# A change to a kernel

A Trainium2 kernel in raw Bass. Each change is traced through the code before it is run; then its result is given, and at the end why.

## The inputs

From the reference program:

~~~python
kernel_name = 'mk_cond_resid_d4_seqx_r8_238b59'
~~~

The reference program's inputs, by name, type and shape:

~~~text
x: float32 [8, 128, 512]
itok_B_0_7: int32 [8]
itok_B_2_6: int32 [8]
itok_B_0_15: int32 [8]
itok_Bx16_0_63: int32 [8, 16]
itok_B_207_1644: int32 [8]
L0_cond_W: float32 [512, 512]
L0_cond_Wr: float32 [8, 512]
L0_cond_A: float32 [8, 16, 512]
L0_cond_B: float32 [8, 512, 16]
L1_cond_W_gate: float32 [1376, 512]
L1_cond_W_up: float32 [1376, 512]
L1_cond_W_down: float32 [512, 1376]
L1_cond_A_gate: float32 [1, 16, 16, 512]
L1_cond_B_gate: float32 [1, 16, 1376, 16]
L1_cond_A_up: float32 [1, 16, 16, 512]
L1_cond_B_up: float32 [1, 16, 1376, 16]
L1_cond_A_down: float32 [1, 16, 16, 1376]
L1_cond_B_down: float32 [1, 16, 512, 16]
L2_cond_weight: float32 [16, 512, 512]
L3_cond_Wq: float32 [4096, 512]
L3_cond_Wk: float32 [1024, 512]
L3_cond_Wv: float32 [1024, 512]
L3_cond_Wo: float32 [512, 4096]
L3_cond_q_norm_w: float32 [128]
L3_cond_k_norm_w: float32 [128]
L3_cond_k_cache: float32 [64, 32, 8, 128]
L3_cond_v_cache: float32 [64, 32, 8, 128]
~~~

## The kernel

This version passes the check below. Parts that the changes do not touch are left out, as marked.

~~~python
import math
from contextlib import ExitStack
import concourse.bass as bass
from concourse import mybir
ALU = mybir.AluOpType
ACT = mybir.ActivationFunctionType
AX = mybir.AxisListType
F32 = mybir.dt.float32
F32R = mybir.dt.float32r
F16 = mybir.dt.float16
BF16 = mybir.dt.bfloat16
I32 = mybir.dt.int32
P = 128
NB, T, D = 8, 128, 512
NT = NB * T
HALF = NT // 2
KD = D // P
E, R = 8, 16
# ... lines 19 to 21 left out
HK, REP, DH = 8, 4, 128
PAGE, NPAGE = 32, 16
CACHED = PAGE * NPAGE
KEYS = CACHED + T
KT = KEYS // P
HB = 2
BLOCKS = HK // HB
STEPS = BLOCKS * NB
GROUPS = STEPS * HB
# ... lines 31 to 38 left out
def build(nc, a, out, x3_dram, turn_dram):
    ds = bass.ds
# ... lines 41 to 67 left out
    kc = [kv.take(f"kc{i}", [P, NPAGE, HB, PAGE]) for i in range(2)]
    vc = [kv.take(f"vc{i}", [P, CACHED // P, HB * DH]) for i in range(2)]
# ... lines 70 to 84 left out
    ident = small.take("ident", [P, P])
# ... lines 86 to 91 left out
    ids = small.take("ids", [1, 2 * NB + NB * NPAGE], I32)
# ... lines 93 to 106 left out
    prob = [ar.take(f"prob{i}", [P, REP, KEYS]) for i in range(2)]
# ... lines 108 to 122 left out
    vn_h, vn_l = ([ov.take(f"vn_{n}{i}", [P, HB, DH], F32R) for i in range(2)] for n in "hl")
    ov = Region(r_xb, 16 * KB)
    k_h, k_l = ([ov.take(f"k_{n}{i}", [P, NPAGE, PAGE], F32R) for i in range(2)] for n in "hl")
    v_h, v_l = ([ov.take(f"v_{n}{i}", [P, CACHED // P, DH], F32R) for i in range(2)] for n in "hl")
# ... lines 127 to 161 left out
    x_sum = [y.take(f"x_sum{i}", [P, KD, T]) for i in range(2)]
    with ExitStack() as ctx:
        ps = ctx.enter_context(nc.psum_tensor("ps", [P, 8, 512], F32))
        s_ps = ps[:, 0:4, :].rearrange("p (s b) n -> p s (b n)", s=2)
        PT, OB, PJ = (4, 5), 6, 7
        def sem(name):
            return ctx.enter_context(nc.semaphore(name))
# ... lines 169 to 174 left out
        k_loaded, v_loaded = ([sem(f"{n}_loaded{i}") for i in range(2)] for n in "kv")
# ... lines 176 to 191 left out
        kc_high, kc_low, vc_high, vc_low = sem("kc_high"), sem("kc_low"), sem("vc_high"), sem("vc_low")
        vn_high, vn_low, q_low = sem("vn_high"), sem("vn_low"), sem("q_low")
        kv_projected, q_projected = sem("kv_projected"), sem("q_projected")
        squared, ms_ready, rstd_ready = sem("squared"), sem("ms_ready"), sem("rstd_ready")
        k_raw_ready, q_raw_ready, k_read, k_roped, q_sine, q_roped = sem("k_raw_ready"), sem("q_raw_ready"), sem("k_read"), sem("k_roped"), sem("q_sine"), sem("q_roped")
        q_cosine = sem("q_cosine")
        k_turned, k_taken, q_turned, q_taken = sem("k_turned"), sem("k_taken"), sem("q_turned"), sem("q_taken")
        scored, masked, exp_done, rden_ready, prob_ready = (
            sem("scored"), sem("masked"), sem("exp_done"), sem("rden_ready"), sem("prob_ready"))
        pt_full, pt_high, pt_low, pv_done = sem("pt_full"), sem("pt_high"), sem("pt_low"), sem("pv_done")
        o_taken, out_projected, out_added = sem("o_taken"), sem("out_projected"), sem("out_added")
        def wait(eng, s, v):
            if not (isinstance(v, int) and v <= 0):
                eng.wait_ge(s, v)
        def settle(eng, n):
            if not isinstance(n, int):
                eng.sem_inc(passed)
        def over_steps(eng, step):
            step(0, 0, False)
            step(1, 1, False)
            with eng.Fori(1, STEPS // 2 - 1) as c:
                step(2 * c, 0, False)
                step(2 * c + 1, 1, False)
            step(STEPS - 2, 0, False)
            step(STEPS - 1, 1, True)
        def over_hidden(eng, tile):
            tile(0, 0)
            tile(1, 1)
            with eng.Fori(1, FT // 2) as c:
# ... lines 221 to 223 left out
        def over_batches(eng, batch):
            batch(0, 0)
            batch(1, 1)
# ... lines 227 to 232 stand in the diff
            sp.dma_start(ids[:], a["ids"]).then_inc(rows_loaded, 16)
            sp.dma_start(xa[:], a["x"]).then_inc(x_loaded, 16)
            for dst, name in ((wr, "wr"), (a0, "a0"), (w0, "w0"), (b0, "b0")):
                sp.dma_start(dst[:], a[name]).then_inc(l0_loaded, 16)
            sp.wait_ge(rows_loaded, 16)
            for b in range(NB):
                row = sp.value_load(ids[0:1, b:b + 1], min_val=0, max_val=15)
                for name, dst in a_raw.items():
                    sp.dma_start(dst[:, b], a[name][ds(row, 1)].rearrange("o p k r -> (o p) k r")).then_inc(lora_loaded, 16)
                for dst, name in ((b_gate, "b_gate"), (b_up, "b_up"), (b_down, "b_down")):
                    sp.dma_start(dst[b * R:(b + 1) * R, :],
                                 a[name][ds(row, 1)].rearrange("o r f -> (o r) f")).then_inc(lora_loaded, 16)
            def load_gu(f, par):
                wait(sp, up_done, 2 * f - 2)
                sp.dma_start(w_gu[par][:], a["w_gu"][ds(f, 1)].rearrange("o p g k n -> (o p) g k n")
# ... lines 248 to 254 left out
            with sp.Fori(1, FT // 2) as c:
# ... lines 256 to 264 left out
            def load_w2(b, par):
                wait(sp, l2_out, b - 1)
                sp.wait_ge(rows_loaded, 16)
# ... lines 268 to 276 stand in the diff
            def load_step(m, par):
                wait(sp, q_projected, 2 * m - 2)
                settle(sp, m)
                wait(sp, q_roped, 2 * m - 2)
                settle(sp, m)
# ... lines 282 to 300 stand in the diff
                sp.wait_ge(w3_loaded, 48 * k)
                wait(sp, out_projected, 16 * (k - 1))
                load_w3(k)
                with sp.Fori(4 * (k - 1) + 1, 4 * k + 1 if k < BLOCKS - 1 else STEPS // 2) as c:
                    load_step(2 * c, 0)
                    load_step(2 * c + 1, 1)
            sp.wait_ge(out_added, GROUPS)
# ... lines 308 to 310 left out
        def _(pool):
# ... lines 312 to 323 left out
            pool.memset(ident[:], 0.0).then_inc(pool_step, 1)
            pool.wait_ge(pool_step, 1)
            pool.affine_select(out=ident[:], in_=ident[:], compare_op=ALU.not_equal, fill=1.0, base=0,
# ... lines 327 to 332 left out
            def b_slices(f, par):
                wait(pool, up_done, 2 * f - 2)
                pool.tensor_copy(b_now[par][:, 0], b_gate[:, ds(f * P, P)])
                pool.tensor_copy(b_now[par][:, 1], b_up[:, ds(f * P, P)]).then_inc(slice_ready, 1)
# ... lines 337 to 342 left out
            def rstd_k(m):
                pool.wait_ge(squared, 10 * m + 2)
                wait(pool, rstd_ready, 3 * m)
                settle(pool, m)
                pool.tensor_scalar(ms[:, 0:HB], ss_k[:], 1.0 / DH, EPS, ALU.mult, ALU.add).then_inc(ms_ready, 1)
                pool.wait_ge(ms_ready, 5 * m + 1)
                pool.tensor_tensor(rs_k[:], ms[:, 0:HB], neghalf[:, 0:HB], ALU.pow).then_inc(rstd_ready, 1)
            def rstd_q(m, s):
                pool.wait_ge(squared, 10 * m + 6 + 4 * s)
                pool.wait_ge(rstd_ready, 3 * m + 1 + s)
                if s == 0 or not isinstance(m, int) or m > 0:
                    wait(pool, masked, 8 * m + 4 * s - 4)
                settle(pool, m)
                pool.tensor_scalar(ms[:], ss_q[:, s], 1.0, DH * EPS, ALU.mult, ALU.add).then_inc(ms_ready, 1)
                pool.wait_ge(ms_ready, 5 * m + 2 + 2 * s)
                pool.tensor_tensor(ms[:], ms[:], neghalf[:], ALU.pow).then_inc(ms_ready, 1)
                pool.wait_ge(ms_ready, 5 * m + 3 + 2 * s)
                settle(pool, m)
                pool.tensor_scalar(rs_q[:, s], ms[:], -1.0, 1.0, ALU.mult, ALU.mult).then_inc(rstd_ready, 1)
            def sine_q(m, par, s):
                pool.wait_ge(q_raw_ready, 2 * m + s + 1)
                wait(pool, q_roped, 2 * m + s)
                settle(pool, m)
                pool.tensor_tensor(part_s[:], q_raw[:], turn[par][:, 1:2, :].to_broadcast([P, REP, DH]), ALU.mult
                                   ).then_inc(q_sine, 1)
            def scale_probs(j, s, h):
                pool.wait_ge(rden_ready, 4 * j + h + 1)
                settle(pool, j)
                pool.tensor_scalar(prob[s][:, h], prob[s][:, h], rden[:, s, h:h + 1], 1.0, ALU.mult, ALU.mult
                                   ).then_inc(prob_ready, 1)
            def low_k(m, par, s):
                pool.wait_ge(kc_high, 2 * m + s + 1)
                wait(pool, scored, 8 * m + 4 * s - 4)
                pool.tensor_tensor(k_l[s][:], kc[par][:, :, s, :], k_h[s][:].bitcast(F32), ALU.subtract).then_inc(kc_low, 1)
            def low_v(m, par, s):
                pool.wait_ge(vc_high, 2 * m + s + 1)
                wait(pool, pv_done, KT * (2 * m + s - 1))
                pool.tensor_tensor(v_l[s][:], vc[par][:, :, s * DH:(s + 1) * DH], v_h[s][:].bitcast(F32), ALU.subtract
# ... lines 381 to 414 stand in the diff
            pe.wait_ge(x_loaded, 16)
            pe.wait_ge(l0_loaded, 64)
            for b in range(NB):
                for k in range(KD):
                    mm = pe.matmul(ps[:, 6, b * E:(b + 1) * E], xa[:, k, b * T:(b + 1) * T], wr[:, k],
                                   start=k == 0, stop=k == KD - 1)
            mm.then_inc(logits_ready, 1)
            for hf in range(2):
                for k in range(KD):
                    mm = pe.matmul(ps[:, hf], a0[:, k], xa[:, k, hf * HALF:(hf + 1) * HALF],
                                   start=k == 0, stop=k == KD - 1)
                mm.then_inc(h0_ready, 1)
            pe.wait_ge(gates_ready, 1)
            pe.wait_ge(consts_ready, 1)
            for hf in range(2):
                for b in range(4 * hf, 4 * hf + 4):
                    mm = pe.transpose(ps[:, 2 + hf, b % 4 * T:(b % 4 + 1) * T], gate_x[:, b], ident[:])
                mm.then_inc(gate_t, 1)
# ... lines 433 to 444 left out
            for w, bank in ((a_gate, 4), (a_up, 6)):
                for hf in range(2):
                    for k in range(KD):
                        mm = pe.matmul(ps[:, bank + hf], w[:, k], xb[:, k, hf * HALF:(hf + 1) * HALF],
                                       start=k == 0, stop=k == KD - 1)
                    mm.then_inc(t_full, 1)
# ... lines 451 to 464 left out
            for hf in range(2):
                for f in range(FT):
                    mm = pe.matmul(ps[:, 4 + hf], a_down[:, f], act[:, f, hf * HALF:(hf + 1) * HALF],
                                   start=f == 0, stop=f == FT - 1)
                mm.then_inc(td_full, 1)
# ... lines 470 to 481 left out
            def adapter(b, par):
                pe.wait_ge(w2_loaded[par], 16 * (b // 2 + 1))
                wait(pe, x3_summed, b - 1)
                for o in range(KD):
                    for k in range(KD):
                        mm = pe.matmul(ps[:, 4 + par, o * T:(o + 1) * T], w2[par][:, k, o * P:(o + 1) * P],
                                       xa[:, k, ds(b * T, T)], start=k == 0, stop=k == KD - 1)
                mm.then_inc(l2_out, 1)
            def turn_x(b, par):
                pe.wait_ge(x3_summed, b + 1)
                wait(pe, acc_ready, b - 1)
                for k in range(KD):
                    mm = pe.transpose(ps[:, 6 + par, k * P:(k + 1) * P], x_sum[par][:, k], ident[:])
                mm.then_inc(x3_turned, 1)
# ... lines 496 to 498 left out
            over_batches(pe, layer2)
            pe.wait_ge(acc_ready, NB)
            def project_kv(m, par):
# ... lines 502 to 535 stand in the diff
                    mm = pe.transpose(ps[:, PJ, h * T:(h + 1) * T], q_rot[:, h], ident[:])
                mm.then_inc(q_turned, 1)
            def score(j, m, par, s, h):
# ... lines 539 to 544 stand in the diff
                pe.matmul(to, q_h[s][:, h], k_h[s][:].rearrange("p j t -> p (j t)"), start=True, stop=False)
                pe.matmul(to, q_h[s][:, h], k_l[s][:].rearrange("p j t -> p (j t)"), start=False, stop=False)
                pe.matmul(to, q_l[s][:, h], k_h[s][:].rearrange("p j t -> p (j t)"), start=False, stop=True)
# ... lines 548 to 637 stand in the diff
                act_e.wait_ge(angle_ready, i + 1)
                act_e.activation(trig[:, i], red[:], ACT.Sin).then_inc(sin_ready, 1)
            act_e.wait_ge(tables_ready, 2)
# ... lines 641 to 654 left out
            def keep_x(b, par):
                act_e.wait_ge(x3_summed, b + 1)
                act_e.dma_start(x3_dram[ds(b, 1)].rearrange("o p k t -> (o p) k t"), x_sum[par][:]).then_inc(x3_stored[par], 16)
                act_e.wait_ge(x3_turned, b + 1)
                act_e.copy(acc[:, ds(b, 1), :].rearrange("p o n -> p (o n)"), ps[:, 6 + par]).then_inc(acc_ready, 1)
            over_batches(act_e, keep_x)
            def square(done, src, heads, dst):
                for h in range(heads):
                    wait(act_e, squared, done + h - 1)
# ... lines 664 to 670 stand in the diff
                act_e.wait_ge(k_raw_ready, m + 1)
                square(10 * m, k_raw, HB, ss_k[:])
            def take_raw_q(m, s):
                act_e.wait_ge(q_projected, 2 * m + s + 1)
                wait(act_e, q_roped, 2 * m + s)
                act_e.copy(q_raw[:], ps[:, PJ]).then_inc(q_raw_ready, 1)
            def square_q(m, s):
                act_e.wait_ge(q_raw_ready, 2 * m + s + 1)
                square(10 * m + 2 + 4 * s, q_raw, REP, ss_q[:, s])
            def take_k(m, par):
                act_e.wait_ge(k_turned, m + 1)
                wait(act_e, scored, 8 * m - 8)
                act_e.copy(k_new[par][:], ps[:, PJ, 0:HB * T]).then_inc(k_taken, 1)
            def take_q(m, s):
                act_e.wait_ge(q_turned, 2 * m + s + 1)
                wait(act_e, scored, 8 * m + 4 * s - 4)
                act_e.copy(q_h[s][:], ps[:, PJ])
                act_e.copy(q_t[s][:], ps[:, PJ]).then_inc(q_taken, 1)
            def exp_scores(j, s, h):
                act_e.wait_ge(masked, 4 * j + h + 1)
                if h == 0:
                    wait(act_e, pt_full, KT * (j - 1))
                act_e.activation(prob[s][:, h], s_ps[:, h % 2, 0:KEYS], ACT.Exp, bias=negmax[:, s, h:h + 1], scale=-1.0,
                                 accum_out=den[:, s, h:h + 1]).then_inc(exp_done, 1)
            def high_probs(i, s, t):
                act_e.wait_ge(pt_full, KT * i + t + 1)
                wait(act_e, pv_done, KT * i + t - 1)
                act_e.copy(pt_h[(s + t) % 2][:], ps[:, PT[(s + t) % 2]]).then_inc(pt_high, 1)
            def high_k(m, par, s):
                act_e.wait_ge(k_loaded[par], 16 * NPAGE * (m // 2 + 1))
                wait(act_e, scored, 8 * m + 4 * s - 4)
                act_e.copy(k_h[s][:], kc[par][:, :, s, :]).then_inc(kc_high, 1)
            def high_v(m, par, s):
                act_e.wait_ge(v_loaded[par], 16 * NPAGE * (m // 2 + 1))
                wait(act_e, pv_done, KT * (2 * m + s - 1))
# ... lines 706 to 763 stand in the diff
            count = [0]
            def link(ins):
# ... lines 766 to 802 left out
            for src, top, one in ((logit, top1, one1), (less, top2, one2)):
# ... lines 804 to 808 left out
                if one is one1:
# ... lines 810 to 827 left out
            for hf in range(2):
                for o in range(KD):
                    n = KD * hf + o
                    dve.wait_ge(l0_out, n + 1)
                    half = slice(hf * HALF, (hf + 1) * HALF)
                    dve.tensor_tensor(xb[:, o, half], xa[:, o, half], ps[:, 4 + n % 2], ALU.add).then_inc(x1_ready, 1)
            def own_rows(dst, bank, hf, done):
                dve.tensor_tensor(dst[:, hf * HALF:(hf + 1) * HALF].rearrange("p (b t) -> p b t", t=T),
                                  ps[:, bank].rearrange("p (b t) -> p b t", t=T),
                                  own[:, 4 * hf:4 * hf + 4].unsqueeze(2).to_broadcast([P, 4, T]), ALU.mult
# ... lines 838 to 842 left out
            def gated(f, par):
                for hf in range(2):
# ... lines 845 to 853 left out
                    dve.tensor_tensor(act[:, ds(f, 1), hf * HALF:(hf + 1) * HALF].rearrange("p o n -> p (o n)"),
# ... lines 855 to 859 left out
            for o in range(KD):
                for hf in range(2):
                    n = 2 * o + hf
                    dve.wait_ge(l1_out, n + 1)
                    half = slice(hf * HALF, (hf + 1) * HALF)
                    dve.tensor_tensor(xa[:, o, half], xb[:, o, half], ps[:, n % 4], ALU.add).then_inc(x2_ready, 1)
            dve.wait_ge(x2_ready, 2 * KD)
            def add_adapter(b, par):
# ... lines 868 to 870 left out
                dve.tensor_tensor(x_sum[par][:], xa[:, :, ds(b * T, T)],
                                  ps[:, 4 + par].rearrange("p (k t) -> p k t", t=T), ALU.add).then_inc(x3_summed, 1)
            over_batches(dve, add_adapter)
            def set_mask(m, par):
                dve.tensor_scalar(mask[par][:, 0:CACHED], iota[:], len_f[:, ds(m % NB, 1)], NEG, ALU.is_ge, ALU.mult
                                  ).then_inc(mask_ready, 1)
# ... lines 877 to 883 stand in the diff
                dve.wait_ge(q_taken, 2 * m + s + 1)
                wait(dve, scored, 8 * m + 4 * s - 4)
                dve.tensor_tensor(q_l[s][:], q_t[s][:], q_h[s][:].bitcast(F32), ALU.subtract).then_inc(q_low, 1)
            def rotate_k(m, par):
                dve.wait_ge(k_raw_ready, m + 1)
# ... lines 889 to 891 left out
                for h in range(HB):
                    for part, f in ((part_ck, 2), (part_sk, 3)):
                        last = dve.scalar_tensor_tensor(
                            out=part[:, h], in0=k_raw[:, h], scalar=rs_k[:, h:h + 1],
                            in1=turn[par][:, f], op0=ALU.mult, op1=ALU.mult)
                last.then_inc(k_read, 1)
# ... lines 898 to 909 stand in the diff
                dve.tensor_tensor(q_rot[:, :, 64:128], part_c[:, :, 64:128], part_s[:, :, 0:64], ALU.add).then_inc(q_roped, 1)
            def mask_scores(j, m, par, s, h):
                if h == 0:
                    dve.wait_ge(rstd_ready, 3 * m + 2 + s)
                if h == 0 and s == 0:
                    dve.wait_ge(mask_ready, m + 1)
                dve.wait_ge(scored, 4 * j + h + 1)
                settle(dve, j)
                x = s_ps[:, h % 2, 0:KEYS]
                dve.tensor_tensor_reduce(x, x, mask[par][:], rs_q[:, s, h:h + 1], 3.4e38, ALU.add, ALU.min,
                                         negmax[:, s, h:h + 1]).then_inc(masked, 1)
            def invert_sum(j, s, h):
                dve.wait_ge(exp_done, 4 * j + h + 1)
                dve.reciprocal(rden[:, s, h:h + 1], den[:, s, h:h + 1]).then_inc(rden_ready, 1)
            def low_probs(i, s, t):
                dve.wait_ge(pt_high, KT * i + t + 1)
                wait(dve, pv_done, KT * i + t - 1)
                x = (s + t) % 2
                dve.tensor_tensor(pt_l[x][:], ps[:, PT[x]], pt_h[x][:].bitcast(F32), ALU.subtract).then_inc(pt_low, 1)
            def take_o(i, s):
                dve.wait_ge(pv_done, KT * (i + 1))
                wait(dve, out_projected, i - 1)
                dve.tensor_copy(o_t[s][:], ps[:, OB]).then_inc(o_taken, 1)
            def add_out(i, b):
                dve.wait_ge(out_projected, i + 1)
                wait(dve, out_added, i)
                to = acc[:, ds(b, 1), :].rearrange("p o n -> p (o n)")
                dve.tensor_tensor(to, ps[:, PJ], to, ALU.add).then_inc(out_added, 1)
# ... lines 938 to 1003 stand in the diff
    import numpy as np
    import concourse.bacc as bacc
    from concourse.bass_utils import run_bass_kernel_spmd
    g = {n: np.asarray(v) for n, v in inputs.items()}
    def pieces(w):
        return w.T.reshape(KD, P, -1).transpose(1, 0, 2)
# ... lines 1010 to 1015 left out
    kvw = [np.stack([pieces(g[f"L3_cond_W{n}"][k * HB * DH:(k + 1) * HB * DH]) for k in range(BLOCKS)]) for n in "kv"]
    arrays = {
# ... lines 1018 to 1031 left out
        "wq": np.stack([pieces(w) for w in g["L3_cond_Wq"].reshape(BLOCKS, -1, D)]),
        "wkv": np.concatenate(kvw, axis=3),
        "wo": g["L3_cond_Wo"].reshape(D, BLOCKS, HB * REP, DH).transpose(1, 3, 2, 0),
        "k_cache": g["L3_cond_k_cache"].reshape(-1, PAGE, BLOCKS, HB, DH).transpose(0, 2, 4, 3, 1),
        "v_cache": g["L3_cond_v_cache"].reshape(-1, PAGE, BLOCKS, HB * DH).transpose(0, 2, 1, 3),
# ... lines 1037 to 1039 left out
        "ids": np.concatenate([g["itok_B_2_6"], g["itok_B_0_15"], g["itok_Bx16_0_63"].reshape(-1)])[None],
# ... lines 1041 to 1049 left out
    o = nc.dram_tensor("result", (NB, T, D), F32, kind="ExternalOutput").ap()
    x3 = nc.dram_tensor("x3_scratch", (NB, P, KD, T), F32, kind="Internal").ap()
# ... lines 1052 to 1055 left out
~~~

## The check

Each version is built for the chip and then run in the instruction-level simulator with its race detector on. The run must end, and the outputs must be finite and agree with the reference within bounds. A version can fail by a data race, a semaphore race, a deadlock, NaN or inf, wrong values, a read of memory that it has not written, or a refusal by the build. The simulator fills memory that was never written with NaN and refuses most reads of bytes that still belong to an earlier tile.

## Change 1, to the kernel above

~~~diff
--- before.py
+++ after.py
@@ -227,6 +227,10 @@
             with eng.Fori(1, NB // 2) as c:
                 batch(2 * c, 0)
                 batch(2 * c + 1, 1)
+        def more(n, ahead):
+            return not isinstance(n, int) or n + ahead < STEPS
+        def key_tile(t):
+            return (t - 1) % KT
         block = ctx.enter_context(nc.Block())
         @block.sync
         def _(sp):
@@ -268,9 +272,33 @@
                 row = sp.value_load(ids[0:1, ds(NB + b, 1)], min_val=0, max_val=15)
                 sp.dma_start(w2[par][:], a["w2"][ds(row, 1)].rearrange("o p k n -> (o p) k n")
                              ).then_inc(w2_loaded[par], 16)
+            def load_keys(m, par):
+                b, k = m % NB, m // NB
+                wait(sp, kc_low, 2 * m - 2)
+                settle(sp, m)
+                for j in range(NPAGE):
+                    page = sp.value_load(ids[0:1, ds(2 * NB + b * NPAGE + j, 1)], min_val=0, max_val=63)
+                    sp.dma_start(kc[par][:, j], a["k_cache"][ds(page, 1), ds(k, 1)].rearrange("g o d s t -> (g o d) s t")
+                                 ).then_inc(k_loaded[par], 16)
+            def load_values(m, par):
+                b, k = m % NB, m // NB
+                wait(sp, vc_low, 2 * m - 2)
+                settle(sp, m)
+                for j in range(NPAGE):
+                    page = sp.value_load(ids[0:1, ds(2 * NB + b * NPAGE + j, 1)], min_val=0, max_val=63)
+                    q = j % 4 * PAGE
+                    sp.dma_start(vc[par][q:q + PAGE, j // 4], a["v_cache"][ds(page, 1), ds(k, 1)].rearrange(
+                        "g o t n -> (g o t) n")).then_inc(v_loaded[par], 16)
             sp.wait_ge(up_done, 2 * FT)
-            over_batches(sp, load_w2)
+            load_w2(0, 0)
+            load_w2(1, 1)
             sp.wait_ge(l1_out, 2 * KD)
+            load_keys(0, 0)
+            with sp.Fori(1, NB // 2) as c:
+                load_w2(2 * c, 0)
+                load_w2(2 * c + 1, 1)
+            load_values(0, 0)
+            load_keys(1, 1)
             for i in range(2):
                 sp.wait_ge(x3_stored[i], 16 * NB // 2)
             sp.wait_ge(tables_stored, 64)
@@ -282,19 +310,10 @@
                 b, k = m % NB, m // NB
                 sp.dma_start(x_now[par][:], x3_dram[ds(b, 1)].rearrange("o p k t -> (o p) k t")).then_inc(step_loaded[par], 16)
                 sp.dma_start(turn[par][:], turn_dram[ds(b, 1)].rearrange("o p f d -> (o p) f d")).then_inc(step_loaded[par], 16)
-                wait(sp, kc_low, 2 * m - 2)
-                settle(sp, m)
-                for j in range(NPAGE):
-                    page = sp.value_load(ids[0:1, ds(2 * NB + b * NPAGE + j, 1)], min_val=0, max_val=63)
-                    sp.dma_start(kc[par][:, j], a["k_cache"][ds(page, 1), ds(k, 1)].rearrange("g o d s t -> (g o d) s t")
-                                 ).then_inc(k_loaded[par], 16)
-                wait(sp, vc_low, 2 * m - 2)
-                settle(sp, m)
-                for j in range(NPAGE):
-                    page = sp.value_load(ids[0:1, ds(2 * NB + b * NPAGE + j, 1)], min_val=0, max_val=63)
-                    q = j % 4 * PAGE
-                    sp.dma_start(vc[par][q:q + PAGE, j // 4], a["v_cache"][ds(page, 1), ds(k, 1)].rearrange(
-                        "g o t n -> (g o t) n")).then_inc(v_loaded[par], 16)
+                if not (isinstance(m, int) and m < 2):
+                    load_keys(m, par)
+                if not (isinstance(m, int) and m < 1):
+                    load_values(m, par)
             load_step(0, 0)
             load_step(1, 1)
             for k in range(1, BLOCKS):
@@ -381,34 +400,33 @@
                                    ).then_inc(vc_low, 1)
             low_k(0, 0, 0)
             low_k(0, 0, 1)
-            low_v(0, 0, 0)
             rstd_k(0)
             sine_q(0, 0, 0)
             rstd_q(0, 0)
             sine_q(0, 0, 1)
             rstd_q(0, 1)
-            for h in range(REP):
+            low_v(0, 0, 0)
+            for h in range(REP - 1):
                 scale_probs(0, 0, h)
+            def half(j, s, v, k):
+                scale_probs(j - 1, 1 - s, REP - 1)
+                if v is None:
+                    return
+                if k and s == 1:
+                    rstd_k(k[0])
+                scale_probs(j, s, 0)
+                low_v(*v)
+                if k:
+                    low_k(*k)
+                    sine_q(*k)
+                scale_probs(j, s, 1)
+                if k:
+                    rstd_q(k[0], k[2])
+                scale_probs(j, s, 2)
             def step(n, par, last):
                 m, j = n + 1, 2 * n + 1
-                low_v(n, par, 1)
-                if not last:
-                    low_k(m, 1 - par, 0)
-                    rstd_k(m)
-                scale_probs(j, 1, 0)
-                if not last:
-                    sine_q(m, 1 - par, 0)
-                    rstd_q(m, 0)
-                for h in range(1, REP):
-                    scale_probs(j, 1, h)
-                if not last:
-                    low_v(m, 1 - par, 0)
-                    low_k(m, 1 - par, 1)
-                    sine_q(m, 1 - par, 1)
-                    scale_probs(j + 1, 0, 0)
-                    rstd_q(m, 1)
-                    for h in range(1, REP):
-                        scale_probs(j + 1, 0, h)
+                half(j, 1, (n, par, 1), (m, 1 - par, 0) if not last else None)
+                half(j + 1, 0, (m, 1 - par, 0) if not last else None, (m, 1 - par, 1) if not last else None)
             over_steps(pool, step)
         @block.tensor
         def _(pe):
@@ -502,34 +520,35 @@
                 blk = m // NB
                 pe.wait_ge(w3_loaded, 48 * (blk + 1))
                 pe.wait_ge(step_loaded[par], 32 * (m // 2 + 1))
-                wait(pe, out_added, 2 * m - 2)
                 wait(pe, q_taken, 2 * m)
                 for k in range(KD):
                     mm = pe.matmul(ps[:, PJ], x_now[par][:, k], w_block("wkv", blk)[:, k, :], start=k == 0, stop=k == KD - 1)
                 mm.then_inc(kv_projected, 1)
             def w_block(name, blk):
                 return w3_set(name, ds(blk % 2, 1) if not isinstance(blk, int) else blk % 2)
-            def project_q(m, par, s):
-                if s == 0:
-                    pe.wait_ge(k_raw_ready, m + 1)
-                    pe.wait_ge(vn_low, m + 1)
-                else:
-                    wait(pe, out_added, 2 * m - 1)
-                    pe.wait_ge(q_taken, 2 * m + 1)
-                for k in range(KD):
+            def project_q(m, par, s, k0, k1):
+                if k0 == 0:
+                    if s == 0 and isinstance(m, int) and m < 2:
+                        pe.wait_ge(k_raw_ready, m + 1)
+                        pe.wait_ge(vn_low, m + 1)
+                    wait(pe, out_added, 2 * m - 2 + s)
+                    if m_is_first(m) and s == 1:
+                        pe.wait_ge(k_taken, 1)
+                for k in range(k0, k1):
                     mm = pe.matmul(ps[:, PJ], x_now[par][:, k],
                                    w_block("wq", m // NB)[:, k, s * REP * DH:(s + 1) * REP * DH],
                                    start=k == 0, stop=k == KD - 1)
-                mm.then_inc(q_projected, 1)
+                if k1 == KD:
+                    mm.then_inc(q_projected, 1)
+            def m_is_first(m):
+                return isinstance(m, int) and m == 0
             def turn_k(m):
-                pe.wait_ge(q_raw_ready, 2 * m + 1)
+                pe.wait_ge(q_taken, 2 * m + 1)
                 pe.wait_ge(k_roped, m + 1)
                 for s in range(HB):
                     mm = pe.transpose(ps[:, PJ, s * T:(s + 1) * T], k_rot[:, s], ident[:])
                 mm.then_inc(k_turned, 1)
             def turn_q(m, s):
-                if s == 0:
-                    pe.wait_ge(k_taken, m + 1)
                 pe.wait_ge(q_raw_ready, 2 * m + s + 1)
                 pe.wait_ge(q_roped, 2 * m + s + 1)
                 for h in range(REP):
@@ -539,6 +558,8 @@
                 if h == 0:
                     pe.wait_ge(q_low, j + 1)
                     pe.wait_ge(kc_low, j + 1)
+                    if s == 0:
+                        pe.wait_ge(k_taken, m + 1)
                 wait(pe, exp_done, 4 * j + h - 1)
                 slot = h % 2
                 to = s_ps[:, slot, 0:CACHED]
@@ -548,90 +569,91 @@
                 pe.matmul(s_ps[:, slot, CACHED:KEYS], q_t[s][:, h], k_new[par][:, s], start=True, stop=True
                           ).then_inc(scored, 1)
             def turn_probs(i, s, t):
-                if t == 0:
-                    pe.wait_ge(prob_ready, 4 * i + 4)
                 wait(pe, pt_low, KT * i + t - 1)
+                c = key_tile(t) * P
                 for h in range(REP):
-                    mm = pe.transpose(ps[:, PT[(s + t) % 2], h * T:(h + 1) * T], prob[s][:, h, t * P:(t + 1) * P], ident[:])
+                    if t == 0:
+                        pe.wait_ge(prob_ready, 4 * i + h + 1)
+                    mm = pe.transpose(ps[:, PT[(s + t) % 2], h * T:(h + 1) * T], prob[s][:, h, c:c + P], ident[:])
                 mm.then_inc(pt_full, 1)
-            def weigh(i, par, s, t):
+            def weigh(i, m, par, s, t):
                 if t == 0:
                     wait(pe, o_taken, i)
-                    pe.wait_ge(vc_low, i + 1)
-                vh, vl = (v_h[s][:, t], v_l[s][:, t]) if t < KT - 1 else (vn_h[par][:, s], vn_l[par][:, s])
+                    pe.wait_ge(vn_low, m + 1)
+                    vh, vl = vn_h[par][:, s], vn_l[par][:, s]
+                else:
+                    if t == 1:
+                        pe.wait_ge(vc_low, i + 1)
+                    vh, vl = v_h[s][:, key_tile(t)], v_l[s][:, key_tile(t)]
                 x = (s + t) % 2
                 pe.wait_ge(pt_high, KT * i + t + 1)
                 pe.matmul(ps[:, OB], vh, pt_h[x][:], start=t == 0, stop=False)
                 pe.matmul(ps[:, OB], vl, pt_h[x][:], start=False, stop=False)
                 pe.wait_ge(pt_low, KT * i + t + 1)
                 pe.matmul(ps[:, OB], vh, pt_l[x][:], start=False, stop=t == KT - 1).then_inc(pv_done, 1)
-            def project_out(i, blk, s, before, value):
+            def project_out(i, blk, s, *before):
                 pe.wait_ge(o_taken, i + 1)
-                pe.wait_ge(before, value)
+                for semaphore, value in before:
+                    pe.wait_ge(semaphore, value)
                 for h in range(REP):
                     mm = pe.matmul(ps[:, PJ], o_t[s][:, h], w_block("wo", blk)[:, s * REP + h, :],
                                    start=h == 0, stop=h == REP - 1)
                 mm.then_inc(out_projected, 1)
             project_kv(0, 0)
-            project_q(0, 0, 0)
+            project_q(0, 0, 0, 0, KD)
+            turn_q(0, 0)
             turn_k(0)
-            turn_q(0, 0)
-            project_q(0, 0, 1)
+            project_q(0, 0, 1, 0, KD)
             turn_q(0, 1)
+            project_kv(1, 1)
             for h in range(REP):
                 score(0, 0, 0, 0, h)
+            def half(i, n, par, s, scores, queries, out_rows):
+                if scores:
+                    score(*scores, 0)
+                if out_rows:
+                    project_out(*out_rows)
+                turn_probs(i, s, 0)
+                turn_probs(i, s, 1)
+                if queries:
+                    project_q(*queries, 0, 2)
+                weigh(i, n, par, s, 0)
+                turn_probs(i, s, 2)
+                if queries:
+                    project_q(*queries, 2, KD)
+                if scores:
+                    score(*scores, 1)
+                weigh(i, n, par, s, 1)
+                turn_probs(i, s, 3)
+                if scores:
+                    score(*scores, 2)
+                if queries:
+                    turn_q(queries[0], s)
+                weigh(i, n, par, s, 2)
+                turn_probs(i, s, 4)
+                weigh(i, n, par, s, 3)
+                if queries and s == 0:
+                    turn_k(queries[0])
+                if scores:
+                    score(*scores, 3)
+                weigh(i, n, par, s, 4)
             def step(n, par, last):
-                i, j, m = 2 * n, 2 * n + 1, n + 1
-                score(j, n, par, 1, 0)
-                if not (isinstance(n, int) and n == 0):
-                    project_out(i - 1, (n - 1) // NB, 1, q_taken, 2 * n + 2)
-                turn_probs(i, 0, 0)
-                turn_probs(i, 0, 1)
-                if not last:
-                    project_kv(m, 1 - par)
-                weigh(i, par, 0, 0)
-                score(j, n, par, 1, 1)
-                turn_probs(i, 0, 2)
-                if not last:
-                    project_q(m, 1 - par, 0)
-                weigh(i, par, 0, 1)
-                turn_probs(i, 0, 3)
-                score(j, n, par, 1, 2)
-                weigh(i, par, 0, 2)
-                turn_probs(i, 0, 4)
-                if not last:
-                    turn_k(m)
-                weigh(i, par, 0, 3)
-                if not last:
-                    turn_q(m, 0)
-                score(j, n, par, 1, 3)
-                weigh(i, par, 0, 4)
-                if not last:
-                    score(j + 1, m, 1 - par, 0, 0)
-                    project_out(i, n // NB, 0, q_taken, 2 * n + 3)
+                i, m = 2 * n, n + 1
+                first = isinstance(n, int) and n == 0
+                if more(n, 1):
+                    kv_read = ((k_raw_ready, n + 2), (vn_low, n + 2))
+                    k_read_out = ((k_taken, n + 2),)
                 else:
-                    project_out(i, n // NB, 0, out_added, 2 * n)
-                turn_probs(i + 1, 1, 0)
-                turn_probs(i + 1, 1, 1)
-                if not last:
-                    project_q(m, 1 - par, 1)
-                weigh(i + 1, par, 1, 0)
-                if not last:
-                    score(j + 1, m, 1 - par, 0, 1)
-                turn_probs(i + 1, 1, 2)
-                weigh(i + 1, par, 1, 1)
-                turn_probs(i + 1, 1, 3)
-                if not last:
-                    score(j + 1, m, 1 - par, 0, 2)
-                weigh(i + 1, par, 1, 2)
-                turn_probs(i + 1, 1, 4)
-                weigh(i + 1, par, 1, 3)
-                if not last:
-                    turn_q(m, 1)
-                    score(j + 1, m, 1 - par, 0, 3)
-                weigh(i + 1, par, 1, 4)
+                    kv_read = ((q_taken, 2 * n + 2),)
+                    k_read_out = ((out_added, 2 * n),)
+                half(i, n, par, 0, (i + 1, n, par, 1), (m, 1 - par, 0) if not last else None,
+                     (i - 1, (n - 1) // NB, 1) + kv_read if not first else None)
+                half(i + 1, n, par, 1, (i + 2, m, 1 - par, 0) if not last else None,
+                     (m, 1 - par, 1) if not last else None, (i, n // NB, 0) + k_read_out)
+                if more(n, 2):
+                    project_kv(n + 2, par)
             over_steps(pe, step)
-            project_out(GROUPS - 1, BLOCKS - 1, 1, out_added, GROUPS - 1)
+            project_out(GROUPS - 1, BLOCKS - 1, 1, (out_added, GROUPS - 1))
         @block.scalar
         def _(act_e):
             for i in range(2):
@@ -664,7 +686,7 @@
                     act_e.activation(junk[:, h % 2], src[:, h], ACT.Square, accum_out=dst[:, h:h + 1]).then_inc(squared, 1)
             def take_kv(m, par):
                 act_e.wait_ge(kv_projected, m + 1)
-                wait(act_e, pv_done, 2 * KT * (m - 1))
+                wait(act_e, pv_done, KT * (2 * m - 3) + 1)
                 act_e.copy(vn_h[par][:], ps[:, PJ, HB * DH:2 * HB * DH]).then_inc(vn_high, 1)
                 wait(act_e, k_read, m)
                 act_e.copy(k_raw[:], ps[:, PJ, 0:HB * DH]).then_inc(k_raw_ready, 1)
@@ -706,58 +728,48 @@
                 act_e.copy(v_h[s][:], vc[par][:, :, s * DH:(s + 1) * DH]).then_inc(vc_high, 1)
             high_k(0, 0, 0)
             high_k(0, 0, 1)
-            high_v(0, 0, 0)
             take_kv(0, 0)
             take_raw_q(0, 0)
             square_q(0, 0)
+            take_q(0, 0)
             take_k(0, 0)
-            take_q(0, 0)
             take_raw_q(0, 1)
             square_q(0, 1)
             take_q(0, 1)
+            high_v(0, 0, 0)
+            take_kv(1, 1)
             for h in range(REP):
                 exp_scores(0, 0, h)
+            def half(i, s, v, k):
+                if v:
+                    exp_scores(i + 1, 1 - s, 0)
+                    high_v(*v)
+                if k:
+                    high_k(*k)
+                high_probs(i, s, 0)
+                high_probs(i, s, 1)
+                high_probs(i, s, 2)
+                if k:
+                    take_raw_q(k[0], s)
+                    square_q(k[0], s)
+                if v:
+                    exp_scores(i + 1, 1 - s, 1)
+                high_probs(i, s, 3)
+                if k:
+                    take_q(k[0], s)
+                high_probs(i, s, 4)
+                if v:
+                    exp_scores(i + 1, 1 - s, 2)
+                if k and s == 0:
+                    take_k(k[0], k[1])
+                if v:
+                    exp_scores(i + 1, 1 - s, 3)
             def step(n, par, last):
-                i, j, m = 2 * n, 2 * n + 1, n + 1
-                exp_scores(j, 1, 0)
-                high_probs(i, 0, 0)
-                high_probs(i, 0, 1)
-                high_v(n, par, 1)
-                if not last:
-                    high_k(m, 1 - par, 0)
-                    take_kv(m, 1 - par)
-                exp_scores(j, 1, 1)
-                high_probs(i, 0, 2)
-                if not last:
-                    take_raw_q(m, 0)
-                high_probs(i, 0, 3)
-                if not last:
-                    square_q(m, 0)
-                exp_scores(j, 1, 2)
-                high_probs(i, 0, 4)
-                if not last:
-                    take_k(m, 1 - par)
-                    take_q(m, 0)
-                exp_scores(j, 1, 3)
-                if not last:
-                    exp_scores(j + 1, 0, 0)
-                high_probs(i + 1, 1, 0)
-                high_probs(i + 1, 1, 1)
-                if not last:
-                    high_v(m, 1 - par, 0)
-                    high_k(m, 1 - par, 1)
-                    take_raw_q(m, 1)
-                    exp_scores(j + 1, 0, 1)
-                high_probs(i + 1, 1, 2)
-                if not last:
-                    square_q(m, 1)
-                high_probs(i + 1, 1, 3)
-                if not last:
-                    exp_scores(j + 1, 0, 2)
-                high_probs(i + 1, 1, 4)
-                if not last:
-                    take_q(m, 1)
-                    exp_scores(j + 1, 0, 3)
+                m = n + 1
+                half(2 * n, 0, (n, par, 1), (m, 1 - par, 0) if not last else None)
+                half(2 * n + 1, 1, (m, 1 - par, 0) if not last else None, (m, 1 - par, 1) if not last else None)
+                if more(n, 2):
+                    take_kv(n + 2, par)
             over_steps(act_e, step)
         @block.vector
         def _(dve):
@@ -877,7 +889,7 @@
             def low_vn(m, par):
                 dve.wait_ge(vn_high, m + 1)
                 dve.wait_ge(k_raw_ready, m + 1)
-                wait(dve, pv_done, 2 * KT * (m - 1))
+                wait(dve, pv_done, KT * (2 * m - 3) + 1)
                 dve.tensor_tensor(vn_l[par][:].rearrange("p s d -> p (s d)"), ps[:, PJ, HB * DH:2 * HB * DH],
                                   vn_h[par][:].rearrange("p s d -> p (s d)").bitcast(F32), ALU.subtract).then_inc(vn_low, 1)
             def low_q(m, s):
@@ -898,12 +910,13 @@
                 dve.wait_ge(k_read, m + 1)
                 dve.tensor_tensor(k_rot[:, :, 0:64], part_ck[:, :, 0:64], part_sk[:, :, 64:128], ALU.add)
                 dve.tensor_tensor(k_rot[:, :, 64:128], part_ck[:, :, 64:128], part_sk[:, :, 0:64], ALU.add).then_inc(k_roped, 1)
-            def rotate_q(m, par, s):
+            def cosine_q(m, par, s):
                 dve.wait_ge(q_raw_ready, 2 * m + s + 1)
                 wait(dve, q_roped, 2 * m + s)
-                wait(dve, q_turned, 2 * m + s)
                 dve.tensor_tensor(part_c[:], q_raw[:], turn[par][:, 0:1, :].to_broadcast([P, REP, DH]), ALU.mult
                                   ).then_inc(q_cosine, 1)
+            def sum_q(m, s):
+                wait(dve, q_turned, 2 * m + s)
                 dve.wait_ge(q_cosine, 2 * m + s + 1)
                 dve.wait_ge(q_sine, 2 * m + s + 1)
                 dve.tensor_tensor(q_rot[:, :, 0:64], part_c[:, :, 0:64], part_s[:, :, 64:128], ALU.add)
@@ -938,66 +951,58 @@
             dve.wait_ge(acc_ready, NB)
             set_mask(0, 0)
             low_vn(0, 0)
+            cosine_q(0, 0, 0)
+            sum_q(0, 0)
             rotate_k(0, 0)
-            rotate_q(0, 0, 0)
             low_q(0, 0)
-            rotate_q(0, 0, 1)
+            cosine_q(0, 0, 1)
+            sum_q(0, 1)
             low_q(0, 1)
-            mask_scores(0, 0, 0, 0, 0)
-            for h in range(1, REP):
+            for h in range(REP):
                 mask_scores(0, 0, 0, 0, h)
-                invert_sum(0, 0, h - 1)
-            invert_sum(0, 0, REP - 1)
+                if h > 0:
+                    invert_sum(0, 0, h - 1)
+            def half(i, s, scores, queries, out_rows):
+                if queries and s == 0:
+                    low_vn(queries[0], queries[1])
+                if scores:
+                    mask_scores(*scores, 0)
+                invert_sum(i, s, REP - 1)
+                if scores:
+                    invert_sum(i + 1, 1 - s, 0)
+                if out_rows:
+                    add_out(*out_rows)
+                low_probs(i, s, 0)
+                low_probs(i, s, 1)
+                if queries and s == 0:
+                    set_mask(queries[0], queries[1])
+                    rotate_k(queries[0], queries[1])
+                low_probs(i, s, 2)
+                if queries:
+                    cosine_q(*queries)
+                if scores:
+                    mask_scores(*scores, 1)
+                if queries:
+                    sum_q(queries[0], s)
+                if scores:
+                    invert_sum(i + 1, 1 - s, 1)
+                low_probs(i, s, 3)
+                if scores:
+                    mask_scores(*scores, 2)
+                if queries:
+                    low_q(queries[0], s)
+                low_probs(i, s, 4)
+                if scores:
+                    invert_sum(i + 1, 1 - s, 2)
+                    mask_scores(*scores, 3)
+                take_o(i, s)
             def step(n, par, last):
-                i, j, m = 2 * n, 2 * n + 1, n + 1
-                mask_scores(j, n, par, 1, 0)
-                if not (isinstance(n, int) and n == 0):
-                    add_out(i - 1, (n - 1) % NB)
-                low_probs(i, 0, 0)
-                low_probs(i, 0, 1)
-                if not last:
-                    low_vn(m, 1 - par)
-                    set_mask(m, 1 - par)
-                mask_scores(j, n, par, 1, 1)
-                invert_sum(j, 1, 0)
-                low_probs(i, 0, 2)
-                if not last:
-                    rotate_k(m, 1 - par)
-                low_probs(i, 0, 3)
-                mask_scores(j, n, par, 1, 2)
-                invert_sum(j, 1, 1)
-                if not last:
-                    rotate_q(m, 1 - par, 0)
-                low_probs(i, 0, 4)
-                if not last:
-                    low_q(m, 0)
-                mask_scores(j, n, par, 1, 3)
-                invert_sum(j, 1, 2)
-                take_o(i, 0)
-                if not last:
-                    mask_scores(j + 1, m, 1 - par, 0, 0)
-                invert_sum(j, 1, 3)
-                add_out(i, n % NB)
-                low_probs(i + 1, 1, 0)
-                low_probs(i + 1, 1, 1)
-                if not last:
-                    mask_scores(j + 1, m, 1 - par, 0, 1)
-                    invert_sum(j + 1, 0, 0)
-                low_probs(i + 1, 1, 2)
-                if not last:
-                    rotate_q(m, 1 - par, 1)
-                low_probs(i + 1, 1, 3)
-                if not last:
-                    mask_scores(j + 1, m, 1 - par, 0, 2)
-                    invert_sum(j + 1, 0, 1)
-                low_probs(i + 1, 1, 4)
-                if not last:
-                    low_q(m, 1)
-                    mask_scores(j + 1, m, 1 - par, 0, 3)
-                    invert_sum(j + 1, 0, 2)
-                take_o(i + 1, 1)
-                if not last:
-                    invert_sum(j + 1, 0, 3)
+                i, m = 2 * n, n + 1
+                first = isinstance(n, int) and n == 0
+                half(i, 0, (i + 1, n, par, 1), (m, 1 - par, 0) if not last else None,
+                     (i - 1, (n - 1) % NB) if not first else None)
+                half(i + 1, 1, (i + 2, m, 1 - par, 0) if not last else None,
+                     (m, 1 - par, 1) if not last else None, (i, n % NB))
             over_steps(dve, step)
             add_out(GROUPS - 1, NB - 1)
 def kernel(**inputs):
~~~

### Trace

1. Hunks in order.
 - Helpers `more` and `key_tile` are added.
 - SP: K and V page loads become `load_keys` and `load_values`. Those for steps 0 and 1 are partly hoisted into layer 2 (kc, vc, k_loaded, v_loaded).
 - Pool: `half` is added, and the last head's scaling moves into the next half.
 - PE: `project_kv` is issued one step ahead, and `project_q` is split into k 0:2 and 2:4. `turn_q` now precedes `turn_k`. Probability tiles are rotated, and `project_out` takes a list of waits (bank PJ=7, PT=4,5, OB=6).
 - ACT and DVE: orders match the above, the `pv_done` bound for vn changes, and `rotate_q` splits into `cosine_q` and `sum_q`.

2. Hoisted loads. `load_keys(0, 0)` comes after `sp.wait_ge(l1_out, 2 * KD)`. `load_values(0, 0)` and `load_keys(1, 1)` come after the w2 loop. `load_step` skips keys for m<2 and values for m<1, so each (m, par) is loaded exactly once: keys 0 and 1, values 0 early, values 1 in `load_step(1, 1)`. Each load adds 16*16=256, matching `16 * NPAGE * (m // 2 + 1)`. Which earlier tile, if any, the `kv` region overlays is in left-out lines, so that stays an unclosed risk. `ids` is covered by the earlier `rows_loaded` wait on SP.

3. Reuse in `load_step(m)`. kc[par] was last read for m-2, and `kc_low` 2m-2 counts both of its halves. `vc_low` 2m-2 does likewise. x_now needs `q_projected` 2m-2, and turn needs `q_roped` 2m-2. `rotate_k(m-2)` stands on DVE before the second `sum_q` of that step, so its read of turn is covered too.

4. Does the earlier `project_kv(n + 2)` wait on a load that SP cannot issue? At n=8, SP first needs `out_projected` 16 for `load_w3(2)`, then loads m=10. `project_out(15)` is in half 0 of step 8 and makes 16, before `project_kv(10)`. The w3 set for k=2 was last used by block 0, whose 16 output projections are then done. `load_step(10)` then needs q_projected 18, which step 7 supplied, and vc_low 18, which Pool reaches in half 0 of step 8. No cycle there.

5. Bank PJ, prologue. kv(0) is read by `take_kv` and `low_vn`; `project_q(0,0,0,..)` waits k_raw_ready 1 and vn_low 1. `turn_q(0,0)` waits q_raw_ready 1. `turn_k` waits q_taken 1. `project_q(0,..,1,..)` waits k_taken 1. `turn_q(0,1)` waits q_raw_ready 2. `project_kv(1,1)` waits q_taken 2. Step 0 has no `project_out`, but m=1 is an int below 2, so `project_q(1,1,0,0,2)` waits k_raw_ready 2 and vn_low 2. DVE does `low_vn(1,1)` first in its half.

6. Bank PJ, middle step n, m=n+1. PJ holds kv(m) from step n-1. `project_out(2n-1)` waits k_raw_ready n+2 and vn_low n+2, which are m+1. `project_q(m,0)` waits out_added 2m-2=2n, the count after `add_out(2n-1)`. `turn_q(m,0)` waits q_raw_ready, and `turn_k` waits q_taken 2m+1. `project_out(2n)` waits k_taken n+2. `project_q(m,1)` waits out_added 2n+1. `project_kv(n+2)` waits q_taken 2n+4, both q takes of m. Every overwrite follows its reader.

7. Bank PJ, end. At n=30, `more(n,2)` is false and no kv(32) is made. At n=31, `project_out(61)` waits q_taken 64, `project_out(62)` waits out_added 62, and the final one waits out_added 63. Symbolic n reaches 29, where n+2=31 is still valid, so `more` returning True is right.

8. Does splitting `project_q` break the accumulation? Between the halves PE writes banks 4 to 6 (`weigh`, `turn_probs`). The Trainium skill's PSUM page limits a start matmul's clearing to its own bank and quadrants, so PJ's bits stand. The only PJ reader in that window would be `take_raw_q`, which waits for the increment at `k1 == KD`.

9. Rotated tiles. t=0 transposes columns 512:640 and uses vn; t=1..4 take columns 0..511 and v_h tiles 0..3. All five are covered once, start is at t=0 and stop at t=4. vn[par] is last read by group 2(m-2)+1 at t=0, count 5(2m-3)+1, exactly the new wait (m=2: 6). `weigh` waits vn_low m+1 at t=0 and vc_low i+1 at t=1. All four heads' prob_ready waits precede t=0's transposes and hold for later t.

10. Ring reuse. g=5i+t has parity s+t; `turn_probs` waits pt_low g-1, freeing g-2. High and low copies wait pv_done g-1. `exp_scores(i+1,.,0)` waits pt_full 5i, so all reads of group i-1's prob are done. Score slots wait exp_done 4j+h-1. These agree.

11. Cycle hunt in one half, with i current and j=i+1. Score 0 needs only prior-half results. Mask 0 follows, then exp 0, `invert_sum(i,3)`, Pool's last head and transpose t=0. `add_out` precedes `low_probs` 0, and its `project_out` needs prior o_taken. high 2 needs pv_done 5i+1 (`weigh` 0), which needs low 0: available. Raw q needs the split's second part, issued after transpose 2, which needs low 0. `sum_q` follows mask 1, whose score 1 was issued before `turn_q`. Pool's sine needs exp 0 through rden, vc_high and kc_high, all early on ACT. `turn_q` leads to `take_q`, high 4, exp 2. Low 3 needs exp 1 and high 3, with `weigh` 1 done. `weigh` 3 needs low 3, and low 4 follows `low_q`. Score 3 needs exp 1; mask 3 needs it and exp 2 first; `weigh` 4 and `take_o` close the half. `take_k` needs `turn_k`, issued before score 3, so no loop forms.

12. End-of-step ACT: `take_kv(n+2)` needs k_read n+2, given by `rotate_k(n+1)` in half 0, and pv_done from half 1's t=0. Its squares use count 10(n+2), after both squares of m. ss_k and rs_k are free because k_read implies the previous rotation used rs_k, which Pool computed from ss_k.

13. Small buffers. k_new is now guarded by `k_taken` m+1 in `score` when s is 0. q_h and k_h reuse needs scored 8m+4s-4, supplied by the previous half. ss_q is overwritten after ACT passed masked of the former use, which followed rstd. `cosine_q` writes part_c after q_roped 2m+s; q_rot is still protected in `sum_q` by q_turned. Whether part_ck shares bytes with part_c is unseen.

14. Pool's last step: the first call has v and no k, the second returns after head 3 of group 63. Pool's prologue scales heads 0..2, and `half(1,...)` does head 3. Tuple lengths match each callee (`project_q` six arguments, `score` five). `half` as a slice name on DVE is only reassigned after the loops that use it.

15. Weighing: every printed count and order closes. The riskiest new access is the early DMA into kc and vc, which only `sp.wait_ge(l1_out, 2 * KD)` and the following w2 loop order against earlier tenants of that region. If it overlaid a tile still live in layer 2, a race would be first. For PSUM the riskiest is PJ, closed by the `kv_read` waits. The forecast is a pass.

Verdict before the run: it passes the check (chance of passing: 77 in 100).

### Result

The version passed the check.

## Why change 1 passed

A near version failed with a data race:

~~~text
RaceCondition: Single-core race (core 0)
READ(k_new1_90) without proper synchronization with prior op WRITE(k_new1_90) which is Activation instruction #95, but this READ is only synchronized with Activation instructions through #94.
Prior Instruction I-8298 : ACT TensorCopy wait:S[k_turned]>=2 out=[dt.float32@k_new1_90_set:[[256, 128], [1, 256]]] in=[dt.float32@ps_set+3584:[[4096, 128], [1, 256]]]  update:S[k_taken]++1
[cut]
~~~

From that version to this one:

~~~diff
--- before.py
+++ after.py
@@ -559,4 +559,6 @@
                     pe.wait_ge(q_low, j + 1)
                     pe.wait_ge(kc_low, j + 1)
+                    if s == 0:
+                        pe.wait_ge(k_taken, m + 1)
                 wait(pe, exp_done, 4 * j + h - 1)
                 slot = h % 2
~~~

The weak place is the first score of each new step. `score(*scores, 0)` opens the PE half, and its last matmul reads `k_new[par][:, s]`. The old PE code waited `k_taken` in `turn_q` for s=0, and `take_k` stood before `take_q` on ACT. The change drops that wait and puts `take_k` after `take_q`, so `q_low` no longer implies the k copy. `k_read_out` does wait `k_taken`, but `project_out` is issued after score 0. The added `pe.wait_ge(k_taken, m + 1)` under `if s == 0` closes this; s=1 follows it in PE order.

The near version lacks exactly those two lines. Its message names the write of k_new1, the copy waiting k_turned>=2, which is `take_k(1, 1)`. The unsynchronised read is likely the matmul of `score(2, 1, 1, 0, 0)`. Its `exp_done` wait is 4*2+0-1=7, met by `exp_scores(1, 1, 2)`, which stands directly before `take_k` on ACT. That is likely #94, one short of #95. m=0 is safe either way, since `project_q(0, 0, 1, 0, KD)` waits `k_taken` 1.

The deciding rule, from the message: a cross-engine read needs a wait that covers the write itself.

On a chip. No chip run of this version is shown, and a pass in the simulator leaves that open.

The trace in hindsight. The forecast was right. Step 13 decided it, with k_new "guarded by `k_taken` m+1", though briefly.
- Step 5, "Step 0 has no `project_out`": only its first half has none; the second half issues `project_out(0, ...)`.
- Step 9, "All four heads' prob_ready waits precede t=0's transposes": each wait stands directly before its own head's transpose.
- Step 14, "`project_q` six arguments": it takes five.
- Step 15, "only `sp.wait_ge(l1_out, 2 * KD)` and the following w2 loop": `sp.wait_ge(up_done, 2 * FT)` also stands before, and `load_keys(0, 0)` precedes the loop.

Steps 2, 13 and 15 left doubts on unseen layout (kc and vc overlay, part_ck against part_c); the pass settles them for the simulator only.

To carry over. When a reordering moves one copy behind another on the producing engine and drops the consumer's wait on it, check the first read of that copy's buffer for a wait that covers the copy itself, placed before the read in issue order.
